# A change to a kernel

A Trainium2 kernel in Tile. Each change is traced through the code before it is run; then its result is given, and at the end why.

## The inputs

From the reference program:

~~~python
kernel_name = 'mk_gnn_ffn_d4_gnn_r16_cf23c2'
~~~

The reference program's inputs, by name, type and shape:

~~~text
x: float32 [625, 512]
src: int32 [10000]
dst: int32 [10000]
edge_weight: float32 [10000]
L0_gnn_W: float32 [512, 512]
L0_gnn_b: float32 [512]
L0_ffn_ln1_g: float32 [512]
L0_ffn_ln1_b: float32 [512]
L0_ffn_Wq: float32 [512, 512]
L0_ffn_bq: float32 [512]
L0_ffn_Wk: float32 [512, 512]
L0_ffn_bk: float32 [512]
L0_ffn_Wv: float32 [512, 512]
L0_ffn_bv: float32 [512]
L0_ffn_Wo: float32 [512, 512]
L0_ffn_bo: float32 [512]
L0_ffn_gate_W: float32 [512, 8]
L0_ffn_gate_b: float32 [8]
L0_ffn_W1: float32 [8, 512, 2048]
L0_ffn_b1: float32 [8, 2048]
L0_ffn_W2: float32 [8, 2048, 512]
L0_ffn_b2: float32 [8, 512]
L1_gnn_W: float32 [512, 512]
L1_gnn_b: float32 [512]
L1_ffn_ln_g: float32 [512]
L1_ffn_ln_b: float32 [512]
L1_ffn_wg_group: float32 [512, 4]
L1_ffn_wg_inner: float32 [4, 512, 8]
L1_ffn_W1: float32 [4, 8, 512, 128]
L1_ffn_b1: float32 [4, 8, 128]
L1_ffn_W2: float32 [4, 8, 128, 512]
L1_ffn_b2: float32 [4, 8, 512]
L1_ffn_gln_g: float32 [4, 512]
L1_ffn_gln_b: float32 [4, 512]
L2_gnn_gate_W: float32 [512, 4]
L2_gnn_gate_b: float32 [4]
L2_gnn_Wl: float32 [4, 2, 512, 512]
L2_gnn_bl: float32 [4, 2, 512]
L2_gnn_Wr: float32 [4, 2, 512, 512]
L2_ffn_W_ih: float32 [4, 2048, 512]
L2_ffn_W_hh: float32 [4, 2048, 512]
L2_ffn_b_ih: float32 [4, 2048]
L2_ffn_b_hh: float32 [4, 2048]
L2_ffn_W_sel: float32 [4, 1536]
L2_ffn_b_sel: float32 [4]
L3_gnn_W1: float32 [512, 1024]
L3_gnn_b1: float32 [1024]
L3_gnn_W2: float32 [1024, 512]
L3_gnn_b2: float32 [512]
L3_ffn_pos_w: float32 [512, 1, 3]
L3_ffn_pos_b: float32 [512]
L3_ffn_qkv_w: float32 [1536, 512]
L3_ffn_qkv_b: float32 [1536]
L3_ffn_wo_w: float32 [512, 512]
L3_ffn_wo_b: float32 [512]
~~~

## The kernel

This version passes the check below. Parts that the changes do not touch are left out, as marked.

~~~python
from contextlib import ExitStack
import concourse.bass as bass
import concourse.tile as tile
from concourse import mybir
from concourse.bass import ds
from concourse._compat import with_exitstack
F32 = mybir.dt.float32
F16 = mybir.dt.float16
BF16 = mybir.dt.bfloat16
I32 = mybir.dt.int32
U32 = mybir.dt.uint32
AF = mybir.ActivationFunctionType
ALU = mybir.AluOpType
AX = mybir.AxisListType
ET = mybir.EngineType
PSUM = bass.MemoryType.PSUM
DRAM = bass.MemoryType.DRAM
N, D, P, NT = 625, 512, 125, 5
KC = D // 128
HALVES = ((0, 313), (313, 312))
EDGES = 10000
EC = EDGES // P
EPS = 1e-5
NEG = -3.0e38
FAR = -1.0e30
HEADS = 8
STEPS = 25
BLOCKS = N // STEPS
# ... lines 29 to 34 stand in the diff
        nc = tc.nc
        pool = lambda name, bufs, **k: stack.enter_context(tc.tile_pool(name=name, bufs=bufs, **k))
        self.keep = pool("keep", 1)
        self.dram = pool("scratch", 1, space=DRAM)
        self.stack = stack
        self.open_mid("right")
        part = self.keep.tile([128, 1], F32, name="part")
        nc.gpsimd.iota(part, pattern=[[0, 1]], base=0, channel_multiplier=1,
                       allow_small_or_imprecise_dtypes=True)
        self.ident = self.keep.tile([128, 128], F32, name="ident")
        nc.vector.tensor_scalar(self.ident, self.iota[:, :128], part, None, op0=ALU.is_equal)
        self.ones = self.keep.tile([128, 128], F32, name="ones")
        nc.vector.memset(self.ones, 1.0)
        nc.sync.dma_start(self.x, ins["x"].rearrange("(t p) d -> p t d", p=P))
        self.graph = {
            k: self.dram.tile([P, NT, N], F32, name=f"graph_{k}") for k in ("weighted", "mean", "sym")
        }
    def open_mid(self, side):
        self.outer, self.inner = (self.stack.enter_context(ExitStack()) for _ in range(2))
        pool = lambda of, name, bufs: of.enter_context(self.tc.tile_pool(name=name + side, bufs=bufs, side=side))
        self.weights = pool(self.outer, "weights", 3)
        self.small = pool(self.outer, "small", 2)
        mid = pool(self.inner, "mid", 1)
        self.iota = mid.tile([128, N], F32, name="iota")
# ... lines 59 to 68 stand in the diff
        self.nc.scalar.dma_start(t, bass.AP(tensor=src.tensor, offset=src.offset, ap=[[0, 128], [1, n]]))
        return t
    def columns(self, pool, ps, src, n, name):
        rows = self.small.tile([128, 128], F32, name="rows")
        self.nc.scalar.dma_start(rows[:n], src)
        return self.flip(pool, ps, rows, n, name)
    def flip(self, pool, ps, rows, n, name):
        pt = ps.tile([128, 512], F32, name="pt")
        self.nc.tensor.transpose(pt[:, :n], rows[:n], self.ident[:n, :n])
        t = pool.tile([128, n], F32, name=name)
        self.nc.vector.tensor_copy(t, pt[:, :n])
        return t
    def rsqrt(self, out, v, shape):
# ... lines 82 to 87 left out
        nc.vector.tensor_scalar(s, s, -0.5, 1.5, op0=ALU.mult, op1=ALU.add)
        nc.vector.tensor_mul(out, out, s)
    def layernorm(self, dst, src, g=None, b=None, st=None):
        nc = self.nc
        mv = self.small.tile([P, NT, 2], F32, name="ln_mv")
        if st is None:
            st = self.small.tile([P, NT, 6], F32, name="ln_st")
            for t in range(NT):
                nc.vector.bn_stats(st[:, t], src[:, t])
        for t in range(NT):
            nc.vector.bn_aggr(mv[:, t], st[:, t])
# ... lines 99 to 102 left out
        for t in range(NT):
            if g is None:
                nc.vector.tensor_scalar(dst[:, t], src[:, t], mv[:, t, 0:1], r[:, t:t + 1],
                                        op0=ALU.subtract, op1=ALU.mult)
            else:
                nc.vector.scalar_tensor_tensor(dst[:, t], src[:, t], mv[:, t, 0:1], g[:P], op0=ALU.subtract, op1=ALU.mult)
                nc.vector.scalar_tensor_tensor(dst[:, t], dst[:, t], r[:, t:t + 1], b[:P], op0=ALU.mult, op1=ALU.add)
    def feature_major(self, ps, dst, src):
        nc = self.nc
        for t in range(NT):
            pt = ps.tile([128, 512], F32, name="pt")
            for k in range(KC):
                nc.tensor.transpose(pt[:, k * P:(k + 1) * P], src[:, t, k * 128:(k + 1) * 128],
                                    self.ident[:P, :P])
            self.copy(t, dst[:, :, t * P:(t + 1) * P], pt[:, :KC * P].rearrange("p (k n) -> p k n", k=KC))
    def copy(self, turn, dst, src):
        if turn % 2:
            self.nc.scalar.copy(dst, src)
        else:
            self.nc.vector.tensor_copy(dst, src)
    def top8(self, values, n, pool):
        nc = self.nc
        mx = pool.tile([P, n, 8], F32, name="top_v")
        at = pool.tile([P, n, 8], U32, name="top_i")
        for i in range(n):
            nc.vector.max(mx[:, i], values[:, i])
            nc.vector.max_index(at[:, i], mx[:, i], values[:, i])
        atf = pool.tile([P, n, 8], F32, name="top_f")
        nc.vector.tensor_copy(atf, at)
        return mx, atf
    def one_hot(self, out, atf, i, weight, n):
# ... lines 134 to 136 left out
        nc.vector.tensor_tensor(out, out, weight.to_broadcast([P, n, 8]), ALU.mult)
# ... lines 138 to 145 left out
    def aggregate_T(self, ps, dst, m, h):
        for f in range(KC):
            for i, (n0, w) in enumerate(HALVES):
                pa = ps.tile([128, 512], F32, name="pa")
                for s in range(NT):
                    self.nc.tensor.matmul(pa[:, :w], h[:, s, f * 128:(f + 1) * 128], m[:, s, n0:n0 + w],
                                          start=s == 0, stop=s == NT - 1)
                self.copy(i, dst[:, f, n0:n0 + w], pa[:, :w])
# ... lines 154 to 163 left out
    def attention(self, qT, kT, v, wo, scale, topk, finish):
# ... lines 165 to 167 left out
        with ExitStack() as st:
            E = st.enter_context
            work = E(tc.tile_pool(name="att", bufs=2))
# ... lines 171 to 182 left out
            def softmax(i):
# ... lines 184 to 192 left out
                if topk:
                    rest = work.tile([P, 2, N], F32, name="rest")
                    for x in range(2):
                        nc.vector.match_replace(rest[:, x], m8[:, x], sc[x], NEG)
# ... lines 197 to 199 left out
                yield
                if topk:
                    n8 = stat.tile([P, 2, 8], F32, name="n8")
                    for x in range(2):
                        nc.vector.max(n8[:, x], rest[:, x])
                    for x in range(2):
                        nc.vector.match_replace(rest[:, x], n8[:, x], rest[:, x], NEG)
                    for x in range(2):
                        nc.vector.scalar_tensor_tensor(p[:, x], rest[:, x], NEG, p[:, x], op0=ALU.is_equal,
                                                       op1=ALU.mult, accum_out=tot[:, x:x + 1])
                nc.vector.reciprocal(rt, tot)
                for x in range(2):
                    if topk or x:
                        nc.scalar.activation(p[:, x], p[:, x], AF.Copy, scale=rt[:, x:x + 1])
                    else:
                        nc.vector.tensor_scalar(p[:, x], p[:, x], rt[:, x:x + 1], None, op0=ALU.mult)
                state[i] = p
                yield
            def transposes(i, x):
# ... lines 219 to 221 left out
                pt = ps.tile([P, 512], F32, name="ptr")
                for k in range(NT):
                    nc.tensor.transpose(pt[:, k * P:(k + 1) * P] if k < 4 else rest_o[:P, x * 128:x * 128 + P],
                                        p[:, x, k * P:(k + 1) * P], self.ident[:P, :P])
                nc.scalar.copy(pT[:, x, :4], pt[:, :4 * P].rearrange("p (k n) -> p k n", k=4))
                if x:
                    dst, src = pT[:, :, 4], rest_o[:P, :256].rearrange("p (x n) -> p x n", x=2)[:, :, :P]
                    if topk:
                        nc.scalar.copy(dst, src)
                    else:
                        nc.vector.tensor_copy(dst, src)
            def pv(i):
                t, c = turns[i]
                _, pT = state.pop(i)
# ... lines 236 to 249 left out
            def project():
                t, oT = state.pop("done")
                out = [scores[half][:P, 768:1024] for half in range(2)]
                for half in range(2):
                    for k in range(PAIRS):
                        nc.tensor.matmul(out[half], oT[:, k], wo[:, k, half * 256:(half + 1) * 256],
# ... lines 256 to 259 left out
            for i in range(n + 3):
                late = state.pop("late", None)
                step = softmax(i) if i < n else iter((0, 0))
                next(step)
# ... lines 264 to 271 left out
                next(step)
# ... lines 273 to 276 left out
def graph_and_L0_gnn(C):
    nc, tc, I = C.nc, C.tc, C.ins
    W0, W1 = 512, N - 512
    with ExitStack() as st:
        E = st.enter_context
        pool = E(tc.tile_pool(name="g", bufs=1))
        hot = E(tc.tile_pool(name="g_hot", bufs=4))
        pse = E(tc.tile_pool(name="g_ps", bufs=1, space=PSUM))
        ps = E(tc.tile_pool(name="g_ps2", bufs=1, space=PSUM))
        src = pool.tile([P, 2, EC], I32, name="edge_i")
        nc.sync.dma_start(src[:, 0], I["src"].rearrange("(p c) -> p c", p=P))
        nc.sync.dma_start(src[:, 1], I["dst"].rearrange("(p c) -> p c", p=P))
# ... lines 289 to 291 left out
        nc.vector.tensor_copy(ef, src)
        iota = pool.tile([P, N], F16, name="iota16")
        nc.vector.tensor_copy(iota, C.iota[:P])
        part = pool.tile([P, 3, EC], F32, name="part")
        short = pool.tile([P, EC], BF16, name="short")
        for k in range(3):
            nc.vector.tensor_copy(short, ew)
            nc.vector.tensor_copy(part[:, k], short)
            if k < 2:
                nc.vector.tensor_sub(ew, ew, part[:, k])
        count = pool.tile([P, NT, N], F32, name="count")
        weighted = pool.tile([P, NT, N], F32, name="weighted")
        def edge_pass(dst, columns, between):
            wide = [pse.tile([P, W0], F32, name=f"wide{t}") for t in range(NT)]
            rest = [pse.tile([P, 4, 128], F32, name=f"rest{i}") for i in range(2)]
            for c in range(EC):
# ... lines 308 to 310 left out
                for t in range(NT):
                    for k, hd in enumerate(moving):
                        first, last = c == 0 and k == 0, c == EC - 1 and k == len(moving) - 1
                        nc.tensor.matmul(wide[t], hs[:, t * P:(t + 1) * P], hd[:, :W0], start=first, stop=last)
                        nc.tensor.matmul(rest[t // 4][:, t % 4, :W1], hs[:, t * P:(t + 1) * P], hd[:, W0:],
                                         start=first and t % 4 == 0, stop=last, skip_group_check=True)
                if between and c % 5 in (1, 3):
                    between.pop(0)()
            for t in range(NT):
                C.copy(t, dst[:, t, :W0], wide[t])
                C.copy(t + 1, dst[:, t, W0:], rest[t // 4][:, t % 4, :W1])
        def hot_dst(c, k=None):
            hd = hot.tile([P, N], BF16, name="hot_dst", tag=f"hot_dst{k}")
            if k is None:
                nc.vector.tensor_scalar(hd, iota, ef[:, 1, c:c + 1], None, op0=ALU.is_equal)
            else:
                nc.vector.tensor_scalar(hd, iota, ef[:, 1, c:c + 1], part[:, k, c:c + 1],
                                        op0=ALU.is_equal, op1=ALU.mult)
            return hd
        edge_pass(count, lambda c: [hot_dst(c)], [])
        T = lambda shape, name: pool.tile(shape, F32, name=name)
# ... lines 332 to 334 left out
        xn, h = T([P, NT, D], "xn"), T([P, NT, D], "h")
        xT = T([128, KC, N], "xT")
        w = C.weight(I["L0_gnn_WT"].rearrange("(k p) n -> p k n", p=128), KC)
# ... lines 338 to 344 left out
        def targets(n0, w_):
            pr = ps.tile([128, 512], F32, name="pt")
            for s in range(NT):
                nc.tensor.matmul(pr[:P, :w_], C.ones[:P, :P], count[:, s, n0:n0 + w_],
                                 start=s == 0, stop=s == NT - 1)
            nc.vector.tensor_copy(drow[:, n0:n0 + w_], pr[:P, :w_])
# ... lines 351 to 357 left out
        def symmetric(m, t, sq, col, row):
            nc.vector.scalar_tensor_tensor(m[:, t], count[:, t], col[:, t:t + 1], row, op0=ALU.mult, op1=ALU.mult)
            diag = m[:, t, t * P:(t + 1) * P]
            nc.vector.scalar_tensor_tensor(diag, C.ident[:P, :P], sq[:, t:t + 1], diag, op0=ALU.mult, op1=ALU.add)
        ssq, tsq = T([P, NT], "ssq"), T([P, NT], "tsq")
        def source_row(t):
# ... lines 364 to 366 left out
            nc.vector.tensor_scalar(dg, C.ident[:P, :P], scol[:, t:t + 1], None, op0=ALU.mult)
            pr = ps.tile([128, 512], F32, name="pt")
            nc.tensor.matmul(pr[:P, :P], C.ones[:P, :P], dg, start=True, stop=True)
            nc.vector.tensor_copy(srow[:, t * P:(t + 1) * P], pr[:P, :P])
# ... lines 371 to 383 left out
        def turn(t):
            pt = ps.tile([128, 512], F32, name="pt")
            for k in range(KC):
                nc.tensor.transpose(pt[:, k * P:(k + 1) * P], xn[:, t, k * 128:(k + 1) * 128], C.ident[:P, :P])
            nc.scalar.copy(xT[:, :, t * P:(t + 1) * P], pt[:, :KC * P].rearrange("p (k n) -> p k n", k=KC))
        def hidden(t):
            ph = ps.tile([128, 512], F32, name="pt")
# ... lines 391 to 393 left out
            po = ps.tile([128, 512], F32, name="pt")
# ... lines 395 to 415 left out
def L0_ffn(C):
    nc, tc, I = C.nc, C.tc, C.ins
    E8, FF = 8, 2048
    W = lambda name: I["L0_ffn_" + name]
    with ExitStack() as st:
        E = st.enter_context
        pool = E(tc.tile_pool(name="a", bufs=1))
        xn = pool.tile([P, NT, D], F32, name="xn")
        ring = E(tc.tile_pool(name="a_w", bufs=RING))
        parts = [(e, q, n) for e in range(E8) for q in range(4) for n in ("W1", "W2")]
        loaded = {}
        def load(upto):
            for key in parts[len(loaded):upto]:
                e, q, n = key
                src = W(n)[e, :, q * 512:(q + 1) * 512] if n == "W1" else W(n)[e, q * 512:(q + 1) * 512, :]
# ... lines 431 to 436 left out
        with ExitStack() as st2:
# ... lines 438 to 441 left out
            with tc.tile_pool(name="a_ps", bufs=2, space=PSUM) as ps:
# ... lines 443 to 466 left out
            def finish(t, out):
                for half in range(2):
                    part = xn[:, t, half * 256:(half + 1) * 256]
# ... lines 470 to 474 left out
        sel = pool.tile([P, NT, E8], F32, name="sel")
        late = pool.tile([P, NT], F32, name="late")
        most = pool.tile([1, 1], I32, name="most")
        with ExitStack() as st2:
# ... lines 479 to 494 left out
            with tc.tile_pool(name="a_ps3", bufs=2, space=PSUM) as ps:
# ... lines 496 to 502 left out
                pr = pool.tile([P, NT, E8], F32, name="probs")
                nc.vector.tensor_tensor(pr, pg, gb[:P, None, :].to_broadcast([P, NT, E8]), ALU.add)
                mx = pool.tile([P, NT], F32, name="gmax")
# ... lines 506 to 527 left out
                top = pool.tile([1, 1], F32, name="top")
# ... lines 529 to 535 left out
                for h in range(E8 * SLOTS // 512):
                    for k in range(KC):
                        pt = ps.tile([128, 512], F32, name="pt")
# ... lines 539 to 542 left out
                for t in range(NT):
                    dg = C.small.tile([P, P], F32, name="junk")
                    nc.vector.tensor_scalar(dg, C.ident[:P, :P], slot[:, t:t + 1], None, op0=ALU.mult)
                    pt = ps.tile([128, 512], F32, name="pt")
# ... lines 547 to 549 left out
            work = E2(tc.tile_pool(name="a_work", bufs=2))
# ... lines 551 to 555 left out
            def first(e, q):
                load(parts.index((e, q, "W1")) + 1 + RING)
                w1 = loaded[e, q, "W1"]
# ... lines 559 to 568 left out
            def second(e, q):
                load(parts.index((e, q, "W2")) + 1 + RING)
                hid, w2 = state[e, q], loaded[e, q, "W2"]
                if q == 0:
                    state[e] = ps_y.tile([128, D], F32, name="y")
                for c in range(4):
                    nc.tensor.matmul(state[e][:SLOTS], hid[:, c], w2[:, c, :], start=q == 0 and c == 0,
# ... lines 576 to 588 left out
            for i, (e, q) in enumerate(steps):
# ... lines 590 to 596 left out
            for t in range(NT):
                nc.vector.scalar_tensor_tensor(C.x[:, t], acc[t], gv[:, t:t + 1], C.x[:, t], op0=ALU.mult, op1=ALU.add)
        count = nc.values_load(most, min_val=0, max_val=N, skip_runtime_bounds_check_because="a number of nodes")
        with tc.If(count > SLOTS):
            L0_late(C, pool, tT, sel)
def L0_late(C, pool, tT, sel):
    nc, tc = C.nc, C.tc
    E8 = 8
    W = lambda name: C.ins["L0_ffn_" + name]
    with ExitStack() as st:
        E = st.enter_context
        pool = E(tc.tile_pool(name="al", bufs=1))
        out = pool.tile([P, NT, D], F32, name="out")
        with tc.tile_pool(name="al_ps", bufs=2, space=PSUM) as ps:
# ... lines 611 to 613 left out
            for t in range(NT):
                pt = ps.tile([128, 512], F32, name="pt")
                nc.tensor.transpose(pt[:E8, :P], sel[:, t], C.ident[:P, :P])
                nc.vector.tensor_copy(selT[:, t], pt[:E8, :P])
# ... lines 618 to 624 left out
        for e in range(E8):
            acc = [ps_o.tile([P, D], F32, name=f"eo{t}") for t in range(NT)]
            for q in range(4):
                w1 = C.weight(W("W1")[e, :, q * 512:(q + 1) * 512].rearrange("(k p) n -> p k n", p=128), KC)
                w2 = C.weight(W("W2")[e, q * 512:(q + 1) * 512, :].rearrange("(k p) n -> p k n", p=128), KC)
                for c in range(4):
                    f = q * 4 + c
                    hid = hid_pool.tile([128, N], F32, name="hid")
                    for n0, n in HALVES:
                        ph = ps_h.tile([128, 512], F32, name="ph")
                        C.linear_T(ph[:, :n], tT, n0, n, w1, c)
                        nc.scalar.activation(hid[:, n0:n0 + n], ph[:, :n], AF.Gelu_apprx_tanh,
                                             bias=b1[:, e * 16 + f:e * 16 + f + 1])
                    for t in range(NT):
                        nc.tensor.matmul(acc[t], hid[:, t * P:(t + 1) * P], w2[:, c, :],
                                         start=f == 0, stop=f == 15)
            for t in range(NT):
                nc.vector.scalar_tensor_tensor(out[:, t], acc[t], sel[:, t, e:e + 1], out[:, t],
                                               op0=ALU.mult, op1=ALU.add)
        for t in range(NT):
            nc.vector.tensor_add(C.x[:, t], C.x[:, t], out[:, t])
def L1_gnn(C):
    nc, tc, I = C.nc, C.tc, C.ins
    with ExitStack() as st:
        E = st.enter_context
# ... lines 650 to 652 left out
        xn = pool.tile([P, NT, D], F32, name="xn")
        C.layernorm(xn, C.x)
        xT = pool.tile([128, KC, N], F32, name="xT")
        C.feature_major(ps, xT, xn)
        w = C.weight(I["L1_gnn_W"].rearrange("(k p) n -> p k n", p=128), KC)
# ... lines 658 to 663 left out
        for t in range(NT):
# ... lines 665 to 668 left out
            nc.vector.scalar_tensor_tensor(y, y, 0.0, xn[:, t], op0=ALU.max, op1=ALU.add)
            nc.gpsimd.tensor_add(C.x[:, t], C.x[:, t], y)
def L1_ffn(C):
    nc, tc, I = C.nc, C.tc, C.ins
    G, EX, NG = 4, 8, 5
    W = lambda name: I["L1_ffn_" + name]
    with ExitStack() as st:
        E = st.enter_context
# ... lines 677 to 682 left out
        lg = pool.tile([P, NT, NG, EX], F32, name="lg")
        nc.vector.memset(lg, FAR)
        with tc.tile_pool(name="c_ps", bufs=2, space=PSUM) as ps:
# ... lines 686 to 693 left out
            for t in range(NT):
                pg = ps.tile([P, G], F32, name="pg")
                C.linear(pg, xT, t, wg)
                nc.vector.tensor_copy(lg[:, t, G, :G], pg)
                pi = ps.tile([P, G * EX], F32, name="pi")
                C.linear(pi, zT, t, wi.rearrange("p k g e -> p k (g e)"))
                nc.vector.tensor_copy(lg[:, t, :G].rearrange("p g e -> p (g e)"), pi)
            b1 = C.columns(pool, ps, W("b1").rearrange("g e h -> (g e) h"), G * EX, "b1")
        n = NT * NG
        tv, tf = C.top8(lg.rearrange("p t g e -> p (t g) e"), n, pool)
# ... lines 704 to 727 left out
        gates = C.dram.tile([128, N], F32, name="gates")
        with tc.tile_pool(name="c_ps1", bufs=2, space=PSUM) as ps:
            for t in range(NT):
                pt = ps.tile([128, 512], F32, name="pt")
                nc.tensor.transpose(pt[:, :P], wide[:, t].rearrange("p g e -> p (g e)"), C.ident[:P, :P])
                C.copy(t, gT[:, t * P:(t + 1) * P], pt[:, :P])
            nc.sync.dma_start(gates, gT)
# ... lines 735 to 745 left out
        def first(g, ex):
            if ex % 4 == 0:
                w1 = C.weights.tile([128, 4, KC, 128], F32, name="w")
                for e in range(4):
                    nc.sync.dma_start(w1[:, e], W("W1")[g, ex + e].rearrange("(k p) h -> p k h", p=128))
                w2 = C.weight(W("W2")[g, ex:ex + 4].rearrange("e h d -> h e d"), 4)
                state["w"] = w1, w2
            w1, w2 = state["w"]
            iw = iw_pool.tile([128, N], F32, name="iw")
            src = gates[32 * g + ex:32 * g + ex + 1, :]
            nc.sync.dma_start(iw, bass.AP(tensor=src.tensor, offset=src.offset, ap=[[0, 128], [1, N]]))
            hid = hid_pool.tile([128, N], F32, name="hid")
            for n0, w in HALVES:
                ph = ps_h.tile([128, 512], F32, name="ph")
                C.linear_T(ph[:, :w], zT, n0, w, w1[:, ex % 4], 0)
# ... lines 761 to 763 left out
            state[g, ex] = hid, w2[:, ex % 4]
        def second(g, ex):
            hid, w2 = state[g, ex]
# ... lines 767 to 771 left out
            for t in range(NT):
                nc.tensor.matmul(state[g][t], hid[:, t * P:(t + 1) * P], w2, start=False, stop=ex == EX - 1)
            if ex == EX - 1:
                norm(g)
        def norm(g):
# ... lines 777 to 790 left out
            for t in range(NT):
                nc.vector.scalar_tensor_tensor(moe[:, t], moe[:, t], mv[:, t, 0:1], gg[:P], op0=ALU.subtract, op1=ALU.mult)
                nc.vector.scalar_tensor_tensor(C.x[:, t], moe[:, t], r[:, t:t + 1], C.x[:, t], op0=ALU.mult, op1=ALU.add)
        steps = [(g, ex) for g in range(G) for ex in range(EX)]
        for i, step in enumerate(steps):
# ... lines 796 to 799 left out
def L2_gnn(C):
    nc, tc, I = C.nc, C.tc, C.ins
    EX = 4
    W = lambda name: I["L2_gnn_" + name]
    with ExitStack() as st:
        E = st.enter_context
        pool = E(tc.tile_pool(name="d", bufs=1))
        m = C.load_graph(pool, "mean")
        xn = pool.tile([P, NT, D], F32, name="xn")
        C.layernorm(xn, C.x)
        xT = pool.tile([128, KC, N], F32, name="xT")
        aT = pool.tile([128, KC, N], F32, name="aT")
        with tc.tile_pool(name="d_ps", bufs=2, space=PSUM) as ps:
            C.feature_major(ps, xT, xn)
# ... lines 814 to 819 left out
            pr = pool.tile([P, NT, 8], F32, name="probs")
            nc.vector.memset(pr, -1.0)
            p4 = pool.tile([P, NT, EX], F32, name="p4")
            nc.vector.tensor_tensor(p4, pg, gb[:P, None, :].to_broadcast([P, NT, EX]), ALU.add)
            mx = pool.tile([P, NT], F32, name="gmax")
            nc.vector.reduce_max(mx, p4, axis=AX.X)
            nc.vector.tensor_tensor(p4, p4, mx[:, :, None].to_broadcast([P, NT, EX]), ALU.subtract)
            nc.scalar.activation(p4, p4, AF.Exp)
            nc.vector.reduce_sum(mx, p4, axis=AX.X)
            nc.vector.reciprocal(mx, mx)
            nc.vector.tensor_tensor(pr[:, :, :EX], p4, mx[:, :, None].to_broadcast([P, NT, EX]), ALU.mult)
            tv, tf = C.top8(pr, NT, pool)
# ... lines 832 to 837 left out
            C.aggregate_T(ps, aT, m, xn)
        work = E(tc.tile_pool(name="d_work", bufs=2))
        ps_h = E(tc.tile_pool(name="d_ps_h", bufs=3, space=PSUM))
        ps_o = E(tc.tile_pool(name="d_ps_o", bufs=4, space=PSUM))
        for e in range(EX):
            wl, wr = (C.weight(W(n)[e, 0].rearrange("(k p) n -> p k n", p=128), KC) for n in ("Wl", "Wr"))
            hT = work.tile([128, KC, N], F32, name="hT")
            for c in range(KC):
                for n0, w in HALVES:
# ... lines 847 to 849 left out
                    nc.scalar.activation(hT[:, c, n0:n0 + w], ph[:, :w], AF.Relu,
                                         bias=bl[:, e * 8 + c:e * 8 + c + 1])
            wl, wr = (C.weight(W(n)[e, 1].rearrange("(k p) n -> p k n", p=128), KC) for n in ("Wl", "Wr"))
            b1 = C.row_bcast(work, W("bl")[e, 1], D, "bl1")
            hw = work.tile([P, NT, D], F32, name="hw")
            for t in range(NT):
                po = ps_o.tile([P, D], F32, name="po")
                C.linear(po, hT, t, wl)
                C.copy(t, hw[:, t], po)
            for t in range(NT):
                po = ps_o.tile([P, D], F32, name="po")
                C.linear(po, hT, t, wr, stop=False)
                C.aggregate(po, m, t, hw, start=False)
                y = work.tile([P, D], F32, name="y")
                nc.vector.tensor_add(y, po, b1[:P])
                nc.scalar.activation(y, y, AF.Relu, scale=gate[:, t, e:e + 1])
                nc.gpsimd.tensor_add(C.x[:, t], C.x[:, t], y)
def L2_ffn(C):
    nc, tc, I = C.nc, C.tc, C.ins
    S = 4
# ... lines 870 to 876 stand in the diff
        kept = [px.tile([P, D], F32, name=f"x{t}") for t in range(NT - 1)]
        st1 = E(ExitStack())
        pool = st1.enter_context(tc.tile_pool(name="e", bufs=1))
        wp = [pool.tile([128, KC, 3, 4, 3, 128], BF16, name=f"wp{e}") for e in range(S)]
        def load_whh(dst, e, g, s0, n):
            q = ORDER[g]
            nc.sync.dma_start(dst, W("WhhT")[:, e, s0:s0 + n, q * D:(q + 1) * D])
        def split(raw, e, g, s0, s):
            part = lambda i: wp[e][:, s0 + s, i, :, g].rearrange("p j (u r) -> p u j r", r=32)
            left = raw[:, s].rearrange("p (u j r) -> p u j r", u=4, j=4)
            nc.scalar.copy(part(0), left)
            nc.vector.tensor_tensor(left, left, part(0), ALU.subtract)
            nc.scalar.copy(part(1), left)
            nc.vector.tensor_tensor(part(2), left, part(1), ALU.subtract)
        halves = [(e, g, s0) for e in range(S) for g in range(3) for s0 in (0, 2)]
        with ExitStack() as st2:
            E2 = st2.enter_context
            p2 = E2(tc.tile_pool(name="e_in", bufs=1))
            xT = p2.tile([128, KC, N], F32, name="xT")
            kept.append(p2.tile([P, D], F32, name="x4"))
            with tc.tile_pool(name="e_ps", bufs=2, space=PSUM) as ps:
# ... lines 898 to 905 left out
            st3 = E2(ExitStack())
            ps = st3.enter_context(tc.tile_pool(name="e_ps1", bufs=2, space=PSUM))
            wx = pool.tile([128, KC, 8], F32, name="wx")
            nc.scalar.dma_start(wx, W("WselT")[:, 8:12])
            wsel = pool.tile([128, 2, 4, 8], F32, name="wsel")
            nc.scalar.dma_start(wsel.rearrange("p a s e -> p (a s) e"), W("WselT")[:, 0:8])
            b = praw.tile([64, 2, 128], F32, name="raw")
            for i, name in enumerate(("b_ih", "b_hh")):
                nc.scalar.dma_start(b[:, i], W(name))
            nc.vector.tensor_add(b[:, 0], b[:, 0], b[:, 1])
            pt = ps.tile([128, 512], F32, name="pt")
# ... lines 917 to 923 stand in the diff
            nc.scalar.dma_start(bsel[:, :S], bass.AP(tensor=src.tensor, offset=src.offset, ap=[[0, 128], [1, S]]))
# ... lines 925 to 935 stand in the diff
                for g, q in enumerate(ORDER):
                    w = C.weight(W("WihT")[e, :, q * 512:(q + 1) * 512].rearrange("(k p) n -> p k n", p=128), KC)
                    turn = e * 4 + g
                    pieces = []
                    for half in halves[turn * 2:turn * 2 + 2]:
                        raw = praw.tile([128, 2, D], F32, name="raw")
                        load_whh(raw, *half, 2)
                        pieces += [(raw, *half, s) for s in range(2)]
                    for n0, n in HALVES:
                        gt = pgt.tile([128, HALVES[0][1], 4], F32, name="gt")
                        for s in range(4):
# ... lines 947 to 955 left out
                            if s % 2 and pieces:
                                split(*pieces.pop(0))
# ... lines 958 to 966 left out
        wo = [pool.tile([128, KC, D], F32, name=f"wo{e}") for e in range(S)]
        for e in range(S):
            load_whh(wo[e], e, 3, 0, KC)
        state = st1.enter_context(tc.tile_pool(name="e_state", bufs=1))
        with tc.tile_pool(name="e_ps3", bufs=1, space=PSUM) as ps:
            recurrence(C, state, ps, wp, wo, wsel, gx, xs, hist)
        st1.close()
        C.open_mid("left")
        with tc.tile_pool(name="e_ps4", bufs=3, space=PSUM) as ps:
            for t in range(NT):
                pt = ps.tile([P, D], F32, name="pt")
                for s in range(KC):
                    nc.tensor.transpose(pt[:, s * 128:(s + 1) * 128], hist[:, 1 + t * P:1 + (t + 1) * P, s], C.ident)
                if t < NT - 1:
                    nc.scalar.copy(C.x[:, t], kept[t])
                    kept[t] = C.x[:, t]
# ... lines 983 to 993 stand in the diff
    res = t_([128, KC], "res")
    ga, go = t_([128, 12], "ga"), t_([128, 4], "go")
    sfi, so = t_([128, 2, 4], "sfi"), t_([128, 4], "so")
    cg = t_([128, 2, 4], "cg")
    prod = t_([128, 2, 4], "prod")
    th = t_([128, 4], "th")
    wso = t_([128, KC, 8], "wso")
    mx, ix = t_([1, 8], "mx"), t_([1, 8], "ix", U32)
    pa = ps.tile([128, 384], F32, name="pa")
    po = ps.tile([128, 128], F32, name="po")
    lg = ps.tile([1, 8], F32, name="lg")
    spare = ps.tile([128, 512], F32, name="spare")
    nc.vector.memset(hT, 0.0)
    nc.vector.memset(hb, 0.0)
    nc.vector.memset(cg, 0.0)
# ... lines 1009 to 1025 stand in the diff
        with nc.Block() as block:
            @block.sync
            def _(sync):
                for b in range(2, BLOCKS):
# ... lines 1030 to 1041 stand in the diff
                    pe.wait_ge(sem["ws"], 1)
                    pe.wait_ge(sem["th"], 1)
# ... lines 1044 to 1086 stand in the diff
                    act.wait_ge(sem["c"], 1)
# ... lines 1088 to 1120 stand in the diff
                        dve.transpose(col[:, :12, :32], pa.rearrange("p (b r) -> p b r", r=32)).then_inc(sem["ta"])
                        wait("ta")
                        dve.reduce_sum(ga, col[:, :12, ::GAP], axis=AX.X).then_inc(sem["ga"])
                        wait("o")
                        dve.transpose(col[:, 12:, :32], po.rearrange("p (s r) -> p s r", r=32)).then_inc(sem["to"])
                        wait("fig")
                        dve.tensor_tensor(prod, sfi, cg, ALU.mult).then_inc(sem["pr"])
                        wait("to")
                        dve.tensor_tensor(go, col[:, 12:, 0], col[:, 12:, 3 * GAP], ALU.add).then_inc(sem["ao"])
                        wait("pr")
                        dve.tensor_tensor(cg[:, 0], prod[:, 0], prod[:, 1], ALU.add).then_inc(sem["c"])
                        wait("so")
# ... lines 1133 to 1144 stand in the diff
            nc.gpsimd.sem_clear(k)
def L3_gnn(C):
    nc, tc, I = C.nc, C.tc, C.ins
    W = lambda name: I["L3_gnn_" + name]
    K2 = 8
    with ExitStack() as st:
        E = st.enter_context
        pool = E(tc.tile_pool(name="f", bufs=1))
        ps = E(tc.tile_pool(name="f_ps", bufs=2, space=PSUM))
        m = C.load_graph(pool, "sym")
        xn = pool.tile([P, NT, D], F32, name="xn")
# ... lines 1156 to 1163 stand in the diff
        b2 = C.row_bcast(pool, W("b2"), D, "b2")
        hT = pool.tile([128, K2, N], F32, name="hT")
        for j in range(2):
            for c in range(4):
                for n0, w in HALVES:
                    ph = ps.tile([128, 512], F32, name="pa")
                    C.linear_T(ph[:, :w], aT, n0, w, w1[j], c)
                    nc.scalar.activation(hT[:, j * 4 + c, n0:n0 + w], ph[:, :w], AF.Relu,
                                         bias=b1[:, j * 4 + c:j * 4 + c + 1])
        w2.append(C.weight(part("W2", 1), KC))
        hw = pool.tile([P, NT, D], F32, name="hw")
        for t in range(NT):
            po = ps.tile([P, D], F32, name="po")
            C.linear(po, hT[:, 0:4], t, w2[0], stop=False)
            C.linear(po, hT[:, 4:8], t, w2[1], start=False)
# ... lines 1179 to 1185 left out
def L3_ffn(C):
    nc, tc, I = C.nc, C.tc, C.ins
    W = lambda name: I["L3_ffn_" + name]
    with ExitStack() as st:
        E = st.enter_context
# ... lines 1191 to 1194 left out
        with tc.tile_pool(name="h_ps", bufs=2, space=PSUM) as ps:
            xn = pool.tile([P, NT, D], F32, name="xn")
            C.layernorm(xn, C.x)
# ... lines 1198 to 1201 left out
            C.feature_major(ps, xT, xn)
# ... lines 1203 to 1207 left out
            for k in range(KC):
                y, x = yT[:, k], xT[:, k]
                nc.vector.tensor_scalar(y, x, pw[:, k, 1:2], pb[:, k:k + 1], op0=ALU.mult, op1=ALU.add)
                nc.vector.scalar_tensor_tensor(y[:, 1:], x[:, :N - 1], pw[:, k, 0:1], y[:, 1:],
                                               op0=ALU.mult, op1=ALU.add)
                nc.vector.scalar_tensor_tensor(y[:, :N - 1], x[:, 1:], pw[:, k, 2:3], y[:, :N - 1],
                                               op0=ALU.mult, op1=ALU.add)
            col = C.columns(pool, ps, W("qkv_b")[0:1024].rearrange("(c p) -> c p", p=128), 8, "col")
            for j, dst in enumerate((qT, kT)):
                w = C.weight(W("qkv_wT")[:, j * 512:(j + 1) * 512].rearrange("(k p) n -> p k n", p=128), KC)
# ... lines 1218 to 1223 left out
            w = C.weight(W("qkv_wT")[:, 1024:1536].rearrange("(k p) n -> p k n", p=128), KC)
# ... lines 1225 to 1229 left out
        w = C.weight(W("wo_wT").rearrange("(k p) n -> p k n", p=128), KC)
        rows = C.out.rearrange("(t p) d -> t p d", p=P)
        def finish(t, out):
            for half in range(2):
                part = C.x[:, t, half * 256:(half + 1) * 256]
                nc.vector.tensor_add(part, part, out[half])
# ... lines 1236 to 1240 left out
    C = Ctx(tc, ins, out, ctx)
    for phase in PHASES:
        phase(C)
def laid_out(inputs):
# ... lines 1245 to 1247 left out
    def gates(name):
        v = a.pop(name)
        v = v.reshape(4, 4, D, *v.shape[2:])
        return np.stack([v[:, 0], v[:, 1], v[:, 3], v[:, 2]], axis=1).reshape(4, 4 * D, *v.shape[3:])
# ... lines 1252 to 1255 left out
    put("L2_ffn_WihT", gates("L2_ffn_W_ih").transpose(0, 2, 1))
    put("L2_ffn_WhhT", gates("L2_ffn_W_hh").reshape(4, 4 * D, KC, 128).transpose(3, 0, 2, 1))
    put("L2_ffn_b_ih", gates("L2_ffn_b_ih").reshape(64, 128))
    put("L2_ffn_b_hh", gates("L2_ffn_b_hh").reshape(64, 128))
# ... lines 1260 to 1276 left out
~~~

## The check

Each version is built for the chip and then run in the instruction-level simulator with its race detector on. The run must end, and the outputs must be finite and agree with the reference within bounds. A version can fail by a data race, a semaphore race, a deadlock, NaN or inf, wrong values, a read of memory that it has not written, or a refusal by the build. The simulator fills memory that was never written with NaN and refuses most reads of bytes that still belong to an earlier tile. Tile gives a tile its slot at its first write; tiles of one tag take their slots in the order in which the code first writes them, while other ready work may be reordered; a deadlock over slots is found when the kernel is built.

## Change 1, to the kernel above

~~~diff
--- before.py
+++ after.py
@@ -29,6 +29,7 @@
 SLOTS = 128
 RING = 5
 GAP = 11
+ROW = 12
 class Ctx:
     def __init__(self, tc, ins, out, stack):
         self.tc, self.nc, self.ins, self.out = tc, tc.nc, ins, out
@@ -59,10 +60,12 @@
         self.nc.gpsimd.iota(self.iota, pattern=[[1, N]], base=0, channel_multiplier=0,
                             allow_small_or_imprecise_dtypes=True)
         self.x = mid.tile([P, NT, D], F32, name="x")
-    def weight(self, src, a, by=None):
+    def weight(self, src, a, behind=None):
         t = self.weights.tile([128, 2048], F32, name="w")
         v = t.rearrange("p (a b) -> p a b", a=a)
-        (by or self.nc.sync).dma_start(v, src)
+        if behind is not None:
+            self.nc.vector.tensor_copy(t[0:1, 0:1], behind)
+        self.nc.sync.dma_start(v, src)
         return v
     def row_bcast(self, pool, src, n, name, bufs=None):
         t = pool.tile([128, n], F32, name=name, **({"bufs": bufs} if bufs else {}))
@@ -870,7 +873,7 @@
     W = lambda name: I["L2_ffn_" + name]
     ORDER = (1, 0, 3, 2)
     gx = C.dram.tile([S, 4, 128, N * 4], F32, name="gx")
-    xs = C.dram.tile([1, N * 8 + 8], F32, name="xs")
+    xs = C.dram.tile([1, (N + 1) * ROW], F32, name="xs")
     with ExitStack() as st:
         E = st.enter_context
         px = E(tc.tile_pool(name="e_px", bufs=1, space=PSUM))
@@ -917,7 +920,9 @@
             nc.tensor.transpose(pt[:, :64], b[:, 0], C.ident[:64, :64])
             bias = p2.tile([128, 64], F32, name="bias")
             nc.vector.tensor_copy(bias, pt[:, :64])
-            sel = p2.tile([P, NT, 8], F32, name="sel")
+            sel = p2.tile([P, NT, ROW], F32, name="sel")
+            nc.vector.memset(sel, 0.0)
+            top, at = p2.tile([P, NT, 8], F32, name="top"), p2.tile([P, NT, 8], U32, name="at")
             bsel = p2.tile([128, 8], F32, name="bsel")
             nc.vector.memset(bsel, FAR)
             src = W("b_sel")
@@ -925,11 +930,15 @@
             for t in range(NT):
                 pt = ps.tile([128, 512], F32, name="pt")
                 C.linear(pt[:P, :8], xT, t, wx)
-                nc.vector.tensor_add(sel[:, t], pt[:P, :8], bsel[:P])
+                nc.vector.tensor_add(sel[:, t, :8], pt[:P, :8], bsel[:P])
             nc.vector.memset(sel[0:1, 0, 0:1], 0.0)
             nc.vector.memset(sel[0:1, 0, 1:8], FAR)
-            nc.scalar.dma_start(xs[0, :N * 8].rearrange("(t p e) -> p t e", p=P, e=8), sel)
-            nc.scalar.dma_start(xs[:, N * 8:], sel[0:1, 0])
+            for t in range(NT):
+                nc.vector.max(top[:, t], sel[:, t, :8])
+                nc.vector.max_index(at[:, t], top[:, t], sel[:, t, :8])
+            nc.vector.tensor_copy(sel[:, :, 8], at[:, :, 0])
+            nc.scalar.dma_start(xs[0, :N * ROW].rearrange("(t p e) -> p t e", p=P, e=ROW), sel)
+            nc.scalar.dma_start(xs[:, N * ROW:], sel[0:1, 0])
             st3.close()
             ps = E2(tc.tile_pool(name="e_ps2", bufs=4, space=PSUM))
             for e in range(S):
@@ -983,11 +992,12 @@
                 nc.vector.tensor_add(C.x[:, t], kept[t], pt)
 def recurrence(C, pool, ps, wp, wo, wsel, gx, xs, hist):
     nc, tc = C.nc, C.tc
-    S = 4
+    S, FIRST = 4, 4
     t_ = lambda shape, name, dtype=F32: pool.tile(shape, dtype, name=name)
     gxb = [t_([128, S * 4, STEPS, 4], f"gxb{i}") for i in range(2)]
-    xsb = [t_([1, STEPS * 8 + 8], f"xsb{i}") for i in range(2)]
+    xsb = [t_([1, (STEPS + 1) * ROW], f"xsb{i}") for i in range(2)]
     xrow = t_([1, 8], "xrow")
+    gi = t_([1, 1], "gi", U32)
     hT = t_([128, KC], "hT")
     col = t_([128, 16, 3 * GAP + 1], "col")
     hb = t_([128, KC, 2 * GAP + 1], "hb", BF16)
@@ -1009,17 +1019,19 @@
     nc.vector.memset(pa, 0.0)
     nc.vector.memset(po, 0.0)
     one = C.ones[0:1, 0:1]
-    names = "x lg mx ix st gs a ta ga fig o to ao pr c so ws th h h1 r hb".split()
+    names = "g x lg mx ix dx pc cl gs a ta ga fig o to ao pr c so ws th h r hb".split()
     sem = {k: nc.alloc_semaphore(f"lstm_{k}") for k in names}
     nums = [getattr(v, "num", v) for v in sem.values()]
     assert nums == list(range(nums[0], nums[0] + len(nums))), nums
     every = range(nums[0], nums[0] + len(nums))
+    for k in ("go", "ga0"):
+        sem[k] = nc.alloc_semaphore(f"lstm_{k}")
     loaded = [nc.alloc_semaphore(f"lstm_dma{i}") for i in range(2)]
     free = [nc.alloc_semaphore(f"lstm_free{i}") for i in range(2)]
     def fetch(b):
         return (nc.sync.dma_start(gxb[b % 2].rearrange("p a u c -> p a (u c)"),
                                   gx[:, :, :, b * STEPS * 4:(b + 1) * STEPS * 4].rearrange("s q p f -> p (s q) f")),
-                nc.sync.dma_start(xsb[b % 2], xs[0:1, b * STEPS * 8:(b + 1) * STEPS * 8 + 8]))
+                nc.sync.dma_start(xsb[b % 2], xs[0:1, b * STEPS * ROW:((b + 1) * STEPS + 1) * ROW]))
     fetch(0)
     fetch(1)
     with tc.tile_critical():
@@ -1030,12 +1042,24 @@
                     sync.wait_ge(free[b % 2], b // 2)
                     for d in fetch(b):
                         d.then_inc(loaded[b % 2], 16)
+            @block.gpsimd
+            def _(pool):
+                with pool.Fori(0, N):
+                    pool.wait_ge(sem["dx"], 1)
+                    pool.wait_ge(sem["pc"], 1)
+                    pool.sem_clear(every)
+                    pool.sem_inc(sem["cl"])
+                    pool.sem_inc(sem["go"])
+                    pool.sem_inc(sem["ga0"])
             @block.tensor
             def _(pe):
-                with pe.Fori(0, N):
+                name = lambda k: f"lstm_pe_{k}"
+                body = lambda k: nc.body(name(k), valid_engines=[ET.PE])
+                cell = pe.alloc_register("lstm_cell")
+                guess = pe.alloc_register("lstm_guess")
+                def logits():
                     pe.wait_ge(sem["x"], 1)
                     pe.matmul(lg, one, xrow, start=True, stop=False)
-                    pe.matmul(spare[:, :256], C.ident, wo[0][:, 0, :256], start=True, stop=True)
                     pe.wait_ge(sem["c"], 1)
                     for s in range(KC):
                         pe.matmul(lg, cg[:, 0, s:s + 1], wsel[:, 1, s], start=False, stop=False)
@@ -1044,43 +1068,70 @@
                     for s in range(KC):
                         m = pe.matmul(lg, th[:, s:s + 1], wso[:, s], start=False, stop=s == KC - 1)
                     m.then_inc(sem["lg"])
-                    pe.matmul(spare[:, :448], C.ident, wo[0][:, 0, :448], start=True, stop=True)
-                    pe.wait_ge(sem["ix"], 1)
-                    cell = nc.values_load(ix[0:1, 0:1], engines=(ET.PE,), min_val=0, max_val=S - 1,
-                                          skip_runtime_bounds_check_because="the argmax of four")
-                    pe.wait_ge(sem["hb"], 1)
-                    def gates(e):
-                        for s in range(KC):
-                            for i in range(3):
-                                for j in range(4):
-                                    m = pe.matmul(pa[32 * j:32 * j + 2 * GAP + 1], hb[:, s],
-                                                  wp[e][:, s, i, j].rearrange("p g n -> p (g n)"),
-                                                  start=s == i == 0, stop=s == KC - 1 and i == 2)
-                                if s == 0 and i == 2:
-                                    pe.sem_clear(every)
-                                    pe.sem_inc(sem["st"])
-                        m.then_inc(sem["a"])
+                def turn(e, parts):
+                    for k in parts:
+                        s, i = divmod(k, 3)
+                        for j in range(4):
+                            m = pe.matmul(pa[32 * j:32 * j + 2 * GAP + 1], hb[:, s],
+                                          wp[e][:, s, i, j].rearrange("p g n -> p (g n)"), start=k == 0, stop=k == 11,
+                                          skip_group_check=True)
+                    return m
+                def tree(reg, k, to):
+                    pe.br_lt(reg, 2, on_true=name(k + "01"), on_false=name(k + "23"))
+                    with body(k + "01"):
+                        pe.br_lt(reg, 1, on_true=name(to(0)), on_false=name(to(1)))
+                    yield
+                    with body(k + "23"):
+                        pe.br_lt(reg, 3, on_true=name(to(2)), on_false=name(to(3)))
+                    yield
+                def guessed(e):
+                    with body(f"guess{e}"):
+                        logits()
+                        pe.wait_ge(sem["hb"], 1)
+                        turn(e, range(FIRST - 1))
+                        pe.wait_ge(sem["ix"], 1)
+                        pe.reg_load(cell, ix[0:1, 0:1])
+                        turn(e, range(FIRST - 1, FIRST))
+                        pe.br_eq(cell, e, on_true=name(f"rest{e}"), on_false=name("missed"))
+                    with body(f"rest{e}"):
+                        turn(e, range(FIRST, FIRST + 1)).then_inc(sem["pc"])
+                        turn(e, range(FIRST + 1, 11))
+                        pe.wait_ge(sem["cl"], 1)
+                        turn(e, range(11, 12)).then_inc(sem["a"])
                         for s in range(KC):
                             for j in range(4):
                                 m = pe.matmul(po[32 * j:32 * j + 1].rearrange("p (u r) -> p u r", r=32), hT[:, s:s + 1],
                                               wo[e][:, s].rearrange("p (u j r) -> p j u r", u=4, j=4)[:, j],
                                               start=s == 0, stop=s == KC - 1)
                         m.then_inc(sem["o"])
-                    with pe.If(cell < 2):
-                        with pe.If(cell < 1):
-                            gates(0)
-                        with pe.Else():
-                            gates(1)
-                    with pe.Else():
-                        with pe.If(cell < 3):
-                            gates(2)
-                        with pe.Else():
-                            gates(3)
+                        pe.br(name("next"))
+                def missed(e):
+                    with body(f"again{e}"):
+                        turn(e, range(FIRST))
+                        pe.br(name(f"rest{e}"))
+                with pe.Fori(0, N):
+                    pe.matmul(spare[:, :256], C.ident, wo[0][:, 0, :256], start=True, stop=True)
+                    pe.wait_ge(sem["g"], 1)
+                    pe.reg_load(guess, gi[0:1, 0:1])
+                    for half in enumerate(tree(guess, "guess", lambda e: f"guess{e}")):
+                        for e in (2 * half[0], 2 * half[0] + 1):
+                            guessed(e)
+                    with body("missed"):
+                        again = tree(cell, "again", lambda e: f"again{e}")
+                        next(again)
+                    for e in (0, 1):
+                        missed(e)
+                    next(again)
+                    for e in (2, 3):
+                        missed(e)
+                    nc.switch_bb(name("next"))
+                logits()
             @block.scalar
             def _(act):
                 for _ in range(N):
+                    act.wait_ge(sem["ga0"], 1).then_inc(sem["ga0"], -1)
                     act.wait_ge(sem["ga"], 1)
-                    act.activation(sfi.rearrange("p g s -> p (g s)"), ga[:, 0:8], AF.Sigmoid).then_inc(sem["ga"], -1)
+                    act.activation(sfi.rearrange("p g s -> p (g s)"), ga[:, 0:8], AF.Sigmoid)
                     act.activation(cg[:, 1], ga[:, 8:12], AF.Tanh).then_inc(sem["fig"])
                     act.wait_ge(sem["ao"], 1)
                     act.activation(so, go, AF.Sigmoid).then_inc(sem["so"])
@@ -1088,33 +1139,34 @@
                     act.activation(th, cg[:, 0], AF.Tanh).then_inc(sem["th"])
             @block.vector
             def _(dve):
-                wait = lambda k: dve.wait_ge(sem[k], 1)
+                wait = lambda k, n=1: dve.wait_ge(sem[k], n)
+                def index():
+                    wait("lg")
+                    dve.max(mx, lg).then_inc(sem["mx"])
+                    wait("mx")
+                    dve.max_index(ix, mx, lg).then_inc(sem["ix"])
+                def of_inputs(b, u):
+                    row = xsb[b % 2]
+                    dve.tensor_copy(gi, row[:, ds(u * ROW + 8, 1)]).then_inc(sem["g"])
+                    dve.tensor_copy(xrow, row[:, ds(u * ROW, 8)]).then_inc(sem["x"])
+                of_inputs(0, 0)
+                dve.memset(cg, 0.0).then_inc(sem["c"])
+                dve.memset(wso, 0.0).then_inc(sem["ws"])
+                dve.memset(th, 0.0).then_inc(sem["th"])
+                dve.memset(hb[:, :, 0], 0.0).then_inc(sem["hb"])
+                index()
                 for b in range(BLOCKS):
                     if b >= 2:
                         dve.wait_ge(loaded[b % 2], 32 * (b // 2))
                     gxs = gxb[b % 2].rearrange("p (e g) u c -> p e g u c", e=S)
-                    if b == 0:
-                        dve.tensor_copy(xrow, xsb[0][:, 0:8]).then_inc(sem["x"])
-                        dve.memset(cg, 0.0).then_inc(sem["c"])
-                        dve.memset(wso, 0.0).then_inc(sem["ws"])
-                        dve.memset(th, 0.0).then_inc(sem["th"])
-                        dve.memset(hb[:, :, 0], 0.0).then_inc(sem["h1"])
                     with dve.Fori(0, STEPS) as u:
-                        wait("lg")
-                        dve.max(mx, lg).then_inc(sem["mx"])
-                        wait("mx")
-                        dve.max_index(ix, mx, lg).then_inc(sem["ix"])
-                        wait("h1")
-                        dve.tensor_tensor(res, hT, hb[:, :, 0], ALU.subtract).then_inc(sem["r"])
-                        dve.tensor_tensor(hb[:, :, GAP], hT, hb[:, :, 0], ALU.subtract).then_inc(sem["r"])
-                        dve.wait_ge(sem["r"], 2)
-                        dve.tensor_tensor(hb[:, :, 2 * GAP], res, hb[:, :, GAP], ALU.subtract).then_inc(sem["hb"])
-                        wait("st").then_inc(sem["st"], -1)
+                        wait("ix").then_inc(sem["dx"])
                         cell = nc.values_load(ix[0:1, 0:1], engines=(ET.DVE,), min_val=0, max_val=S - 1,
                                               skip_runtime_bounds_check_because="the argmax of four")
+                        wait("go").then_inc(sem["go"], -1)
                         dve.tensor_copy(col[:, :, 3 * GAP], gxs[:, ds(cell, 1), :, ds(u, 1), :].rearrange("p a g u c -> p (a g) (u c)")
                                         ).then_inc(sem["gs"])
-                        dve.tensor_copy(xrow, xsb[b % 2][:, ds(u * 8 + 8, 8)]).then_inc(sem["x"])
+                        of_inputs(b, u + 1)
                         wait("gs")
                         dve.tensor_copy(hist[:, ds(u + b * STEPS, 1)].rearrange("p a k -> p (a k)"), hT)
                         wait("a")
@@ -1133,12 +1185,16 @@
                         dve.tensor_tensor(wso, wsel[:, 0], so[:, :, None].to_broadcast([128, KC, 8]), ALU.mult
                                           ).then_inc(sem["ws"])
                         wait("th")
+                        dve.tensor_tensor(hb[:, :, 0], th, so, ALU.mult).then_inc(sem["h"])
                         dve.tensor_tensor(hT, th, so, ALU.mult).then_inc(sem["h"])
-                        wait("h")
-                        dve.tensor_copy(hb[:, :, 0], hT).then_inc(sem["h1"])
+                        wait("h", 2)
+                        dve.tensor_tensor(res, hT, hb[:, :, 0], ALU.subtract).then_inc(sem["r"])
+                        dve.tensor_tensor(hb[:, :, GAP], hT, hb[:, :, 0], ALU.subtract).then_inc(sem["r"])
+                        wait("r", 2)
+                        dve.tensor_tensor(hb[:, :, 2 * GAP], res, hb[:, :, GAP], ALU.subtract).then_inc(sem["hb"])
+                        index()
                     if b < BLOCKS - 2:
                         dve.drain().then_inc(free[b % 2])
-                dve.wait_ge(sem["h"], 1)
                 dve.tensor_copy(hist[:, N], hT)
         nc.gpsimd.drain()
         for k in list(sem.values()) + loaded + free:
@@ -1156,8 +1212,8 @@
         C.layernorm(xn, C.x)
         part = lambda n, j: (W(n)[:, j * 512:(j + 1) * 512] if n == "W1" else W(n)[j * 512:(j + 1) * 512, :]
                              ).rearrange("(k p) n -> p k n", p=128)
-        w1 = [C.weight(part("W1", j), KC, nc.scalar) for j in range(2)]
-        w2 = [C.weight(part("W2", 0), KC, nc.scalar)]
+        w1 = [C.weight(part("W1", j), KC, xn[0:1, NT - 1, 0:1]) for j in range(2)]
+        w2 = [C.weight(part("W2", 0), KC, xn[0:1, NT - 1, 0:1])]
         aT = pool.tile([128, KC, N], F32, name="aT")
         C.aggregate_T(ps, aT, m, xn)
         b1 = C.columns(pool, ps, W("b1").rearrange("(c p) -> c p", p=128), K2, "b1")
~~~

### Trace

1. Hunks in order.
 - `ROW = 12` is new.
 - `weight` swaps `by` for `behind`, a one-element vector copy into the slot before the sync DMA.
 - `xs` becomes `[1, (N + 1) * ROW]`. `sel` is widened to 12 and zeroed. `top` and `at` hold a per-node argmax, which goes to column 8.
 - `recurrence` gets `gi`, wider `xsb` and `FIRST = 4`.
 - Semaphores: `g dx pc cl` join `every`; `st` and `h1` leave; `go` and `ga0` stand outside it.
 - GpSimd gets a loop that clears. PE guesses the cell and repeats on a miss.
 - ACT is gated by `ga0`. DVE is rotated, with `index()` at the end of a step.
 - L3 weights use `behind=xn[0:1, NT - 1, 0:1]`.

2. Are the `xs` shapes right? The body writes 625*12 = 7500 floats from `[125, 5, 12]`, and the tail writes 12 from `sel[0:1, 0]`, 7512 = 626*12 in all. Block 24 fetches 600*12 to (25*25+1)*12 = 7512. `xsb` holds 26*12 = 312, and block 24 reads 7512-7200 = 312. At u=24, `of_inputs` reads row 25: columns 300..307 and 308, inside the tile.

3. Is every byte of `sel` written? `nc.vector.memset(sel, 0.0)` covers 9..11, the add covers 0..7, and the copy of `at[:, :, 0]` fills 8. `max` and `max_index` take 8 values. Row 0 holds 0 then FAR, so its guess is 0. Padding columns carry FAR through `bsel`, so guesses stay in 0..3. `gi` is U32, copied from an exact small float.

4. Does the guess preserve the values? `guessed(e)` runs parts 0..2, waits for `ix`, loads `cell`, runs part 3 and branches. A hit goes on with parts 4..11. On a miss, `again{cell}` issues parts 0..3 anew with `start=k == 0`. By the Trainium skill's PSUM page that first matmul clears the written bits of its bank and quadrant and overwrites, so the wrong partial sum is gone. Each j has its own quadrant (rows 32j to 32j+22). Parts are then 4..11 of the right cell. Numerically sound.

5. `hb`: `hb[:, :, 0]` and `hT` are both th*so, and both increment `h`. `wait("h", 2)` covers both, then `wait("r", 2)` covers the residuals, and the last write increments `hb`. PE's reads of `hb` ended at `a`, and its reads of `hT` ended at `o`, both waited by DVE earlier in the step. The final `hist[:, N]` copy follows `wait("h", 2)` as well.

6. `xrow` and `gi`: DVE rewrites them after `go`, which follows `pc`. `pc` sits on a part-4 matmul, behind the logits matmuls and behind the `gi` load and the `ix` load whose value the branch used. `ix` is rewritten only in the next `index()`. Closed by `pool.wait_ge(sem["pc"], 1)`.

7. Semaphores, step 0. DVE's prologue gives g=1, x=1, c=1, ws=1, th=1, hb=1. PE runs the logits, lg=1; DVE makes mx=1, ix=1, then dx=1. PE passes `ix` and part 4 gives pc=1. Pool sees dx and pc, clears all 24, then cl=1, go=1, ga0=1. PE reaches `pe.wait_ge(sem["cl"], 1)`. Here cl was 0 before Pool's increment, so the wait means what it should. Part 11 gives a=1.

8. Gates outside `every`: DVE takes `go` and decrements it; ACT does the same with `ga0`. Pool's next increment needs dx of the next step, hence `th` of this one, hence ACT past its gate. Both are back at 0 before they rise again. ACT's `ga` keeps its 1 until the clear, and ACT looks at `ga` only past `ga0`, which rises after the clear. Closed.

9. Does `cl` get the same treatment? In step 0 PE waits for cl>=1 and does not decrement it. The only thing that lowers it is `pool.sem_clear(every)`, since `cl` lies in `names`. So at the start of step 1, cl is still 1. PE increments pc with the completion of part 4, runs parts 5..10, then waits for cl>=1. Pool, once it sees dx and pc, clears and raises cl again. Between pc and the wait, nothing makes PE wait for Pool's clear of step 1. If Pool is late, step 0's increment meets the wait.

10. What follows then? PE issues part 11, whose completion makes a=1, and the `po` group makes o=1. A clear landing afterwards wipes `a`. DVE, past `go`, stays at `wait("a")`. PE could also reach the next step's `g` and `x` waits and pass them on old ones. The wait exists to keep `a` behind the clear, and from step 1 on it does not enforce that.

11. Does time hide it? Parts 5..10 are 24 matmuls of 384 columns, several microseconds at either clock by the skill's N/2.4 or N/1.2 gap, while Pool needs a few sequencer instructions once dx and pc hold. dx precedes pc nearly always, since both follow `ix`. In a timed run cl would be cleared and raised well before PE looks, and values would be right. That is timing, not an order: the two increments are indistinguishable to the wait. It recurs in steps 1..624, middle trips included.

12. Is it ordered in some other way? Pool's clear of step k+1 is after PE's wait of step k, through pc. The clear and the wait of step k+1 have only pc before both. No line closes this.

13. Remaining waits: `g`, `x`, `c`, `ws`, `th`, `hb` and `ix` of the next step come after PE's `cl` wait, so they rest on it too. In a step DVE's all come after `go`, but for the wait for `ix` that raises `dx`. The last trip: `logits()` after the loop consumes x, c, ws and th of step 624; DVE's `index()` takes lg and ends. Pool made 625 rounds and has nothing outstanding. No hang by count.

14. L3 weights: three `weight` calls fill three slots, and `w2.append` comes after the matmuls on `w1`. The copy into `t[0:1, 0:1]` is a vector write of SBUF, overwritten by the DMA that Tile orders behind it.

15. Weighing: layout, guess repair, data order and the counts hold. The fault is `cl`: the previous step's increment can meet PE's wait, and the clear is not ordered with that wait. Values would likely survive in simulated time, so the forecast is a semaphore race found by the detector at about step 1. The doubt is whether the detector counts a wait that by timing came after the clear.

Verdict before the run: it fails with a semaphore race (chance of passing: 35 in 100).

### Result

The version failed with a semaphore race.

~~~text
SemaphoreRace: PE (I-13595) waits for semaphore $107 lstm_cl >= 1 but is not ordered after Pool (I-13515) (cleared it to 0), which can make it false again: on hardware the wait may pass before that, after it, or never.
~~~

## Trying a fix

Steps 9 to 12 found this fault. I-13595 is PE's wait on $107 lstm_cl >= 1; I-13515 is Pool's clear through every. An earlier trip's increment can satisfy the wait, so PE must consume each increment, and cl must leave the cleared range.

~~~diff
--- before.py
+++ after.py
@@ -1020,10 +1020,10 @@
     nc.vector.memset(po, 0.0)
     one = C.ones[0:1, 0:1]
-    names = "g x lg mx ix dx pc cl gs a ta ga fig o to ao pr c so ws th h r hb".split()
+    names = "g x lg mx ix dx pc gs a ta ga fig o to ao pr c so ws th h r hb".split()
     sem = {k: nc.alloc_semaphore(f"lstm_{k}") for k in names}
     nums = [getattr(v, "num", v) for v in sem.values()]
     assert nums == list(range(nums[0], nums[0] + len(nums))), nums
     every = range(nums[0], nums[0] + len(nums))
-    for k in ("go", "ga0"):
+    for k in ("cl", "go", "ga0"):
         sem[k] = nc.alloc_semaphore(f"lstm_{k}")
     loaded = [nc.alloc_semaphore(f"lstm_dma{i}") for i in range(2)]
@@ -1097,5 +1097,5 @@
                         turn(e, range(FIRST, FIRST + 1)).then_inc(sem["pc"])
                         turn(e, range(FIRST + 1, 11))
-                        pe.wait_ge(sem["cl"], 1)
+                        pe.wait_ge(sem["cl"], 1).then_inc(sem["cl"], -1)
                         turn(e, range(11, 12)).then_inc(sem["a"])
                         for s in range(KC):
~~~

PE now lowers cl itself, as DVE does go and ACT does ga0. Pool can raise it again only after the next pc, which PE issues behind that decrement, so each wait meets its own trip's increment and a follows the clear. The 23 names left in every stay consecutive, and the final loop still clears cl. The risk is a further race among the cleared semaphores, or a data hazard, that this message hid. Chance of passing: 77 in 100.

The patched version passed the check.

The run confirms the cure in the simulator; the patched version was not run on a chip. No overlap or part of the change is given up, and no other printed place needs mending. The cause's "cl must leave the cleared range" is not shown: with PE lowering `cl` before the next `pc`, each wait can pass only on the increment behind its own trip's clear. Neither half was run alone.

## Why change 1 failed

The deciding rule is the detector's, as its message shows: a wait and a clear that can make its condition false again have to be ordered, one way or the other. In trip 0 the count itself puts the wait after that trip's clear, since `cl` starts at 0; a count left at 1 does not.

By the code a chip can be harmed if the clear comes late enough to wipe `a`; the matmuls in between make this unlikely, but they are no order, and it was not run. Before the change PE itself issued the clear, then `pe.sem_inc(sem["st"])`, ahead of its later `a`, so no handshake with Pool existed.

The trace in hindsight. The trace's forecast was right. Step 9 decided it, and steps 10 and 12 carried it through.

Step 11 is false in "several microseconds at either clock". The 24 matmuls go to four column tiles at partitions 32j, which the Trainium skill's TensorE page says run concurrently. At full overlap that leaves about 6 * 384 columns: 0.96 µs warm or 1.92 µs cold, issue costs aside. The point that time is no order stands.

The result answers the doubt in step 15: the detector goes by order, whatever the timing. Its message gives no times and no trip, so "about step 1" remains likely. Nothing in steps 9 to 12 rested on left-out lines. The patched version's pass shows no second fault behind the first.

To carry over. When a bulk clear moves to another engine, check that the wait for its acknowledgement can pass only on the increment behind the same round's clear. One way is that the waiter lowers the semaphore before it allows the next round. Trace trip 1 as well as trip 0, since an unconsumed value shows only from there on.
